# A change to a kernel

A Trainium2 kernel in Tile. Each change is traced through the code before it is run; then its result is given, and at the end why.

## The reference

~~~python
import numpy as np
import jax
import jax.numpy as jnp
def _softmax(x, axis=-1):
    return jax.nn.softmax(x, axis=axis)
def _gelu(x):
    return jax.nn.gelu(x, approximate=True)
def _silu(x):
    return jax.nn.silu(x)
def _sigmoid(x):
    return jax.nn.sigmoid(x)
def _layernorm(x, axis=-1, eps=1e-05):
    m = jnp.mean(x, axis=axis, keepdims=True)
    v = jnp.var(x, axis=axis, keepdims=True)
    return (x - m) / jnp.sqrt(v + eps)
def _scatter_add(tgt, idx, src, axis=0):
    return tgt.at[idx].add(src)
def _segment_sum(src, seg, n):
    return jax.ops.segment_sum(src, seg, n)
kernel_name = 'mk_seq_postln_d1_jaxref_r8_642313'
def setup_inputs(seed: int=0):
    np.random.seed(seed)
    _w = jnp.asarray
    def _L0_attn_setup():
        import jax, jax.numpy as jnp
        import numpy as np
        D_MODEL = 128
        NUM_HEADS = 16
        HEAD_DIM = D_MODEL // NUM_HEADS
        ALPHA = 1.0
        key = jax.random.key(seed)
        ks = jax.random.split(key, 9)
        B, T, D = (2, 256, D_MODEL)
        s = 1.0 / np.sqrt(D)
        inp = {'x': jax.random.normal(ks[0], (B, T, D), dtype=jnp.float32), 'Wq': jax.random.uniform(ks[1], (D, D), jnp.float32, -s, s), 'bq': jax.random.uniform(ks[2], (D,), jnp.float32, -s, s), 'Wk': jax.random.uniform(ks[3], (D, D), jnp.float32, -s, s), 'bk': jax.random.uniform(ks[4], (D,), jnp.float32, -s, s), 'Wv': jax.random.uniform(ks[5], (D, D), jnp.float32, -s, s), 'bv': jax.random.uniform(ks[6], (D,), jnp.float32, -s, s), 'Wo': jax.random.uniform(ks[7], (D, D), jnp.float32, -s, s), 'bo': jax.random.uniform(ks[8], (D,), jnp.float32, -s, s)}
        return inp
    _L0_attn_in = _L0_attn_setup()
    def _L0_ffn_setup():
        import jax, jax.numpy as jnp
        import numpy as np
        D_IN, D_HID = (128, 512)
        def _ternary(key, shape):
            return jax.random.randint(key, shape, -1, 2).astype(jnp.float32)
        def _tlin(x, w, s):
            return jnp.einsum('bsi,oi->bso', x, w) * s
        key = jax.random.key(seed)
        ks = jax.random.split(key, 12)
        inv = lambda fan: 1.0 / np.sqrt(fan).astype(np.float32)
        return {'x': jax.random.normal(ks[0], (4, 256, D_IN), dtype=jnp.float32), 'w1_w': _ternary(ks[1], (D_HID, D_IN)), 'w1_s': jax.random.uniform(ks[2], (D_HID,), dtype=jnp.float32) * inv(D_IN), 'w2_w': _ternary(ks[3], (D_HID, D_IN)), 'w2_s': jax.random.uniform(ks[4], (D_HID,), dtype=jnp.float32) * inv(D_IN), 'h1_w': _ternary(ks[5], (D_HID, D_HID)), 'h1_s': jax.random.uniform(ks[6], (D_HID,), dtype=jnp.float32) * inv(D_HID), 'h2_w': _ternary(ks[7], (D_HID, D_HID)), 'h2_s': jax.random.uniform(ks[8], (D_HID,), dtype=jnp.float32) * inv(D_HID), 'w3_w': _ternary(ks[9], (D_IN, D_HID)), 'w3_s': jax.random.uniform(ks[10], (D_IN,), dtype=jnp.float32) * inv(D_HID)}
    _L0_ffn_in = _L0_ffn_setup()
    _d = {'L0_attn_x': _L0_attn_in['x'], 'L0_attn_Wq': _L0_attn_in['Wq'], 'L0_attn_bq': _L0_attn_in['bq'], 'L0_attn_Wk': _L0_attn_in['Wk'], 'L0_attn_bk': _L0_attn_in['bk'], 'L0_attn_Wv': _L0_attn_in['Wv'], 'L0_attn_bv': _L0_attn_in['bv'], 'L0_attn_Wo': _L0_attn_in['Wo'], 'L0_attn_bo': _L0_attn_in['bo'], 'L0_ffn_w1_w': _L0_ffn_in['w1_w'], 'L0_ffn_w1_s': _L0_ffn_in['w1_s'], 'L0_ffn_w2_w': _L0_ffn_in['w2_w'], 'L0_ffn_w2_s': _L0_ffn_in['w2_s'], 'L0_ffn_h1_w': _L0_ffn_in['h1_w'], 'L0_ffn_h1_s': _L0_ffn_in['h1_s'], 'L0_ffn_h2_w': _L0_ffn_in['h2_w'], 'L0_ffn_h2_s': _L0_ffn_in['h2_s'], 'L0_ffn_w3_w': _L0_ffn_in['w3_w'], 'L0_ffn_w3_s': _L0_ffn_in['w3_s']}
    _x0 = _d['L0_attn_x']
    _d['L0_attn_x'] = jax.random.normal(jax.random.fold_in(jax.random.key(seed), 1), (32, 256, 128), dtype=_x0.dtype)
    del _x0
    return _d
def reference(L0_attn_x, L0_attn_Wq, L0_attn_bq, L0_attn_Wk, L0_attn_bk, L0_attn_Wv, L0_attn_bv, L0_attn_Wo, L0_attn_bo, L0_ffn_w1_w, L0_ffn_w1_s, L0_ffn_w2_w, L0_ffn_w2_s, L0_ffn_h1_w, L0_ffn_h1_s, L0_ffn_h2_w, L0_ffn_h2_s, L0_ffn_w3_w, L0_ffn_w3_s):
    def _L0_attn_ref(x, Wq, bq, Wk, bk, Wv, bv, Wo, bo):
        import jax, jax.numpy as jnp
        import numpy as np
        D_MODEL = 128
        NUM_HEADS = 16
        HEAD_DIM = D_MODEL // NUM_HEADS
        ALPHA = 1.0
        B, T, D = x.shape
        H, hd = (NUM_HEADS, HEAD_DIM)
        def split_heads(y):
            return y.reshape(B, T, H, hd).transpose(0, 2, 1, 3)
        Q = split_heads(x @ Wq.T + bq)
        K = split_heads(x @ Wk.T + bk)
        V = split_heads(x @ Wv.T + bv)
        scores = jnp.einsum('bhid,bhjd->bhij', Q, K) / jnp.sqrt(jnp.float32(hd))
        t = jnp.arange(T)
        delta = t[:, None] - t[None, :]
        causal_mask = delta < 0
        decay = jnp.where(causal_mask, 0.0, -delta.astype(jnp.float32) ** ALPHA)
        scores = jnp.where(causal_mask, -jnp.inf, scores) + decay
        attn = jax.nn.softmax(scores, axis=-1)
        out = jnp.einsum('bhij,bhjd->bhid', attn, V)
        out = out.transpose(0, 2, 1, 3).reshape(B, T, D)
        return out @ Wo.T + bo
    def _L0_ffn_ref(x, w1_w, w1_s, w2_w, w2_s, h1_w, h1_s, h2_w, h2_s, w3_w, w3_s):
        import jax, jax.numpy as jnp
        import numpy as np
        D_IN, D_HID = (128, 512)
        def _ternary(key, shape):
            return jax.random.randint(key, shape, -1, 2).astype(jnp.float32)
        def _tlin(x, w, s):
            return jnp.einsum('bsi,oi->bso', x, w) * s
        h = jax.nn.silu(_tlin(x, w1_w, w1_s)) * _tlin(x, w2_w, w2_s)
        h = jax.nn.gelu(_tlin(h, h1_w, h1_s), approximate=False)
        h = jax.nn.gelu(_tlin(h, h2_w, h2_s), approximate=False)
        return _tlin(h, w3_w, w3_s)
    x = L0_attn_x
    x = _layernorm(x + _L0_attn_ref(x, L0_attn_Wq, L0_attn_bq, L0_attn_Wk, L0_attn_bk, L0_attn_Wv, L0_attn_bv, L0_attn_Wo, L0_attn_bo), axis=-1)
    x = _layernorm(x + _L0_ffn_ref(x, L0_ffn_w1_w, L0_ffn_w1_s, L0_ffn_w2_w, L0_ffn_w2_s, L0_ffn_h1_w, L0_ffn_h1_s, L0_ffn_h2_w, L0_ffn_h2_s, L0_ffn_w3_w, L0_ffn_w3_s), axis=-1)
    return x
_drawn_inputs = setup_inputs
def setup_inputs(seed=0):
    import zlib
    import numpy as np
    out = dict(_drawn_inputs(seed))
    spreads = {}
    factors = {'L0_attn_bq': 8.0,
     'L0_attn_bk': 8.0,
     'L0_ffn_w1_w': 8.0,
     'L0_ffn_w1_s': 8.0,
     'L0_ffn_w2_w': 8.0,
     'L0_ffn_w2_s': 8.0,
     'L0_ffn_h1_w': 8.0,
     'L0_ffn_h1_s': 8.0,
     'L0_ffn_h2_w': 8.0,
     'L0_ffn_h2_s': 8.0,
     'L0_ffn_w3_w': 8.0,
     'L0_ffn_w3_s': 8.0}
    for name, (base, spread) in spreads.items():
        noise = np.random.default_rng([zlib.crc32(name.encode()), seed]).standard_normal(out[name].shape)
        drawn = base * np.exp(spread * noise) if base else spread * noise
        out[name] = jnp.asarray(drawn.astype(out[name].dtype))
    for name, factor in factors.items():
        out[name] = (out[name] * factor).astype(out[name].dtype)
    return out
~~~

## The kernel

This version passes the check below.

~~~python
from contextlib import ExitStack
import concourse.bass as bass
import concourse.tile as tile
from concourse import mybir
from concourse.masks import make_identity
from concourse._compat import with_exitstack
F32 = mybir.dt.float32
F32R = mybir.dt.float32r
BF16 = mybir.dt.bfloat16
AF = mybir.ActivationFunctionType
ALU = mybir.AluOpType
AX = mybir.AxisListType
PSUM = bass.MemoryType.PSUM
P = 128
B, T, D = 32, 256, 128
H, HD = 16, 8
W = 8
LATER, EXTRA, ROWS1, ROWS2 = 52, 60, 62, 64
G, C = 4, 4
HID = 512
KC = HID // P
NPAIR = B // 2
TOK = 2 * T
NT = TOK // P
BIG = -(2.0**100)
EPS = 1e-5
@with_exitstack
def tile_attn_ffn(
    ctx: ExitStack,
    tc: tile.TileContext,
    x: bass.AP,
    wqT: bass.AP,
    wkT: bass.AP,
    wvT: bass.AP,
    woT: bass.AP,
    bq: bass.AP,
    bk: bass.AP,
    bv: bass.AP,
    bo: bass.AP,
    w1T: bass.AP,
    w2T: bass.AP,
    h1T: bass.AP,
    h2T: bass.AP,
    w3T: bass.AP,
    s1: bass.AP,
    s2: bass.AP,
    sh1: bass.AP,
    sh2: bass.AP,
    s3: bass.AP,
    out: bass.AP,
):
    nc = tc.nc
    const = ctx.enter_context(tc.tile_pool(name="const", bufs=1))
    xv = x.rearrange("(n t p) d -> n p t d", t=NT, p=P)
    ov = out.rearrange("(n t p) d -> n p t d", t=NT, p=P)
    enter = ctx.enter_context
    xpool = enter(tc.tile_pool(name="xin", bufs=4))
    stats = enter(tc.tile_pool(name="stats", bufs=3))
    xtp = enter(tc.tile_pool(name="xtp", bufs=2))
    hlp = enter(tc.tile_pool(name="hlp", bufs=1))
    mp = enter(tc.tile_pool(name="mp", bufs=2))
    def load_x(n):
        t = xpool.tile([P, NT, D], F32, name=f"x_{n}", tag="x")
        nc.sync.dma_start(out=t, in_=xv[n])
        return t
    xs = {0: load_x(0)}
    ident = const.tile([P, P], F32, name="ident")
    make_identity(nc, ident)
    ident_b = const.tile([P, P], BF16, name="ident_b")
    nc.vector.tensor_copy(ident_b, ident)
    half = const.tile([P, NT], F32, name="half")
    nc.gpsimd.memset(half, -0.5)
    qs = [const.tile([P, W, TOK], F32R, name=f"qs{i}") for i in range(2)]
    ks = [const.tile([P, W, TOK], F32R, name=f"ks{i}") for i in range(2)]
    wq_sb = const.tile([P, D], F32, name="wq_sb")
    wk_sb = const.tile([P, D], F32, name="wk_sb")
    bq_sb = const.tile([P, 1], F32, name="bq_sb")
    bk_sb = const.tile([P, 1], F32, name="bk_sb")
    wv_sb = const.tile([P, D], F32, name="wv_sb")
    bv_sb = const.tile([P, D], F32, name="bv_sb")
    wo_sb = const.tile([P, D], F32, name="wo_sb")
    bo_sb = const.tile([P, D], F32, name="bo_sb")
    tri_q = const.tile([P, P], BF16, name="tri_q")
    sctx = ctx.enter_context(ExitStack())
    setup = sctx.enter_context(tc.tile_pool(name="setup", bufs=1))
    raws = []
    for src, nm in ((wqT, "q"), (wkT, "k")):
        raw = setup.tile([P, D], F32, name=f"raw{nm}")
        nc.scalar.dma_start(out=raw, in_=src)
        raws.append(raw)
    for dst, src in ((bq_sb, bq), (bk_sb, bk)):
        for p in range(2):
            nc.scalar.dma_start(
                out=dst[64 * p : 64 * p + 64, :],
                in_=src.rearrange("(f p) d e -> p d e f", p=2)[p],
            )
    nc.scalar.dma_start(out=wv_sb, in_=wvT)
    nc.scalar.dma_start(out=bv_sb, in_=bv.to_broadcast([P, D]))
    nc.scalar.dma_start(out=bo_sb, in_=bo.to_broadcast([P, D]))
    for a in range(G):
        nc.scalar.dma_start(
            out=wo_sb[C * HD * a : C * HD * (a + 1), :],
            in_=woT[:, :, a, :].rearrange("c d o -> (c d) o"),
        )
    for raw, dst in zip(raws, (wq_sb, wk_sb)):
        nc.vector.tensor_copy(
            dst.rearrange("i (p d g) -> i p d g", p=2, g=W),
            raw.rearrange("i (g p d) -> i p d g", p=2, g=W),
        )
    nc.vector.tensor_scalar(wq_sb, wq_sb, HD**-0.5, None, ALU.mult)
    nc.vector.tensor_scalar(bq_sb, bq_sb, HD**-0.5, None, ALU.mult)
    def numbers(rows, step, nm):
        t = setup.tile([rows, TOK], F32, name=nm)
        nc.gpsimd.iota(
            t, pattern=[[0, 2], [step, T]], base=0, channel_multiplier=0,
            allow_small_or_imprecise_dtypes=True,
        )
        return t
    qrows, krows = numbers(2 * W, -1, "minus_i"), numbers(4 * W, 1, "j")
    nc.gpsimd.affine_select(
        out=qrows, in_=qrows, pattern=[[0, TOK]], base=-W, channel_multiplier=1,
        compare_op=ALU.is_ge, fill=1.0,
    )
    nc.gpsimd.affine_select(
        out=krows, in_=krows, pattern=[[0, TOK]], base=W - 1, channel_multiplier=-1,
        compare_op=ALU.is_ge, fill=1.0,
    )
    def within(value, lo, hi, nm):
        t = setup.tile([W, TOK], F32, name=nm)
        nc.gpsimd.memset(t, value)
        nc.gpsimd.affine_select(
            out=t, in_=t, pattern=[[0, 2], [1, T]], base=-lo, channel_multiplier=0,
            compare_op=ALU.is_ge, fill=0.0,
        )
        nc.gpsimd.affine_select(
            out=t, in_=t, pattern=[[0, 2], [-1, T]], base=hi, channel_multiplier=0,
            compare_op=ALU.is_ge, fill=0.0,
        )
        return t
    early = [within(1.0, P * h, P * h + 63, f"early{h}") for h in range(2)]
    late = [within(BIG, P * h + 64, P * h + 127, f"late{h}") for h in range(2)]
    def stack_constants(i, eng):
        nc.vector.memset(qs[i].bitcast(F32), 0.0)
        nc.gpsimd.memset(ks[i].bitcast(F32), 0.0)
        for p in range(2):
            for dst, rows, k in ((qs[i], qrows, 2), (ks[i], krows, 4)):
                at = 64 * p + EXTRA
                nc.sync.dma_start(out=dst[at : at + k, :, :].bitcast(F32), in_=rows)
            for h in range(2):
                at = 64 * p + LATER + h
                for dst, row in ((qs[i], early[h]), (ks[i], late[h])):
                    eng.dma_start(out=dst[at : at + 1, :, :].bitcast(F32), in_=row)
    stack_constants(0, nc.scalar)
    zero = setup.tile([P, P], F32, name="zero")
    nc.gpsimd.memset(zero, 0.0)
    tr = setup.tile([P, P], F32, name="tr")
    nc.gpsimd.affine_select(
        out=tr, in_=zero, pattern=[[-1, P]], base=0, channel_multiplier=1,
        compare_op=ALU.is_ge, fill=BIG,
    )
    nc.vector.tensor_copy(tri_q, tr)
    vaug = []
    for i in range(2):
        t = const.tile([P, NT, H, 32], F32, name=f"vaug{i}")
        nc.gpsimd.memset(t, 0.0)
        nc.gpsimd.memset(t[:, :, :, HD : HD + 1], 1.0)
        vaug.append(t)
    w1_sb = const.tile([P, HID], F32, name="w1_sb")
    w2_sb = const.tile([P, HID], F32, name="w2_sb")
    h1_sb = const.tile([P, KC, HID], F32, name="h1_sb")
    h2_sb = const.tile([P, KC, HID], F32, name="h2_sb")
    w3_sb = const.tile([P, KC, D], F32, name="w3_sb")
    s3_sb = const.tile([P, D], F32, name="s3_sb")
    sc = {}
    nc.gpsimd.dma_start(out=w1_sb, in_=w1T)
    nc.gpsimd.dma_start(out=w2_sb, in_=w2T)
    for nm, src in (("s1", s1), ("s2", s2), ("sh1", sh1), ("sh2", sh2)):
        sc[nm] = const.tile([P, KC], F32, name=nm)
        nc.gpsimd.dma_start(out=sc[nm], in_=src)
    nc.gpsimd.dma_start(out=s3_sb, in_=s3.to_broadcast([P, D]))
    nc.gpsimd.dma_start(out=h1_sb, in_=h1T.rearrange("(k p) o -> p k o", p=P))
    nc.gpsimd.dma_start(out=h2_sb, in_=h2T.rearrange("(k p) o -> p k o", p=P))
    nc.gpsimd.dma_start(out=w3_sb, in_=w3T.rearrange("(k p) o -> p k o", p=P))
    for k in range(KC):
        nc.gpsimd.tensor_tensor(w3_sb[:, k, :], w3_sb[:, k, :], s3_sb, ALU.mult)
    def layernorm(y, dst, nm):
        st = stats.tile([P, NT, 6], F32, name=f"st{nm}", tag="st")
        mv = stats.tile([P, NT, 2], F32, name=f"mv{nm}", tag="mv")
        rs = stats.tile([P, NT], F32, name=f"rs{nm}", tag="rs")
        for t in range(NT):
            nc.vector.bn_stats(st[:, t, :], y[:, t, :])
        for t in range(NT):
            nc.vector.bn_aggr(mv[:, t, :], st[:, t, :])
        nc.vector.tensor_scalar(rs, mv[:, :, 1], EPS, None, ALU.add)
        nc.gpsimd.tensor_tensor(rs, rs, half, ALU.pow)
        for t in range(NT):
            nc.vector.tensor_scalar(
                dst[:, t, :], y[:, t, :], mv[:, t, 0:1], rs[:, t : t + 1], ALU.subtract, ALU.mult
            )
    ps_s1 = enter(tc.tile_pool(name="ps_s1", bufs=1, space=PSUM))
    ps_s2 = enter(tc.tile_pool(name="ps_s2", bufs=1, space=PSUM))
    ps_w = enter(tc.tile_pool(name="ps_w", bufs=4, space=PSUM))
    def work(nm):
        return ps_w.tile([P, 512], F32, name=nm, tag="work")
    pin = tc.keep_in_program_order
    def mm(*args, **kw):
        return pin(nc.tensor.matmul(*args, **kw))
    def transpose(*args):
        return pin(nc.tensor.transpose(*args))
    def act(*args, **kw):
        return pin(nc.scalar.activation(*args, **kw))
    def act_copy(*args):
        return pin(nc.scalar.copy(*args))
    pairs = {}
    def halves(n, ps, bias, nm):
        hi = hlp.tile([P, TOK], F32R, name=f"{nm}hi_{n}", tag=f"{nm}hi")
        act(hi, ps, AF.Identity, bias=bias)
        lo = hlp.tile([P, TOK], F32R, name=f"{nm}lo_{n}", tag=f"{nm}lo")
        nc.vector.scalar_tensor_tensor(
            lo, ps, bias, hi.bitcast(F32), ALU.add, ALU.subtract
        )
        return hi, lo
    def stack(n):
        for nm, order in (("q", (0, 0, 1, 1)), ("k", (0, 1, 0, 1))):
            for r, part in enumerate(order):
                nc.sync.dma_start(
                    out=pairs[n][nm][r::W, :, :].bitcast(F32),
                    in_=pairs[n][nm + "s"][part].bitcast(F32),
                )
    def project(n):
        xn = xs[n]
        if n + 1 < NPAIR:
            xs[n + 1] = load_x(n + 1)
        pt = work(f"pxT_{n}")
        for t in range(NT):
            transpose(pt[:, t * P : (t + 1) * P], xn[:, t, :], ident)
        xT = xtp.tile([P, TOK], F32, name=f"xT_{n}", tag="xT")
        nc.vector.tensor_copy(xT, pt)
        for t in range(NT):
            nc.gpsimd.tensor_tensor(xn[:, t, :], xn[:, t, :], bo_sb, ALU.add)
        yield
        pq = work(f"pq_{n}")
        mm(pq, lhsT=wq_sb, rhs=xT, start=True, stop=True)
        q = halves(n, pq, bq_sb, "q")
        yield
        pk = work(f"pk_{n}")
        mm(pk, lhsT=wk_sb, rhs=xT, start=True, stop=True)
        k = halves(n, pk, bk_sb, "k")
        m = mp.tile([P, 2, 2, H], F32, name=f"m_{n}", tag="m")
        pairs[n] = dict(
            q=qs[n % 2], k=ks[n % 2], qs=q, ks=k, m=m, xT=xT, xb=xs.pop(n)
        )
    def project_values(n):
        xT, v = pairs[n]["xT"], vaug[n % 2]
        pairs[n]["v"] = v
        pv = work(f"pv_{n}")
        for t in range(NT):
            mm(
                pv[:, t * D : (t + 1) * D], lhsT=xT[:, t * P : (t + 1) * P], rhs=wv_sb,
                start=True, stop=True,
            )
        for t in range(NT):
            nc.vector.tensor_tensor(
                v[:, t, :, 0:HD],
                pv[:, t * D : (t + 1) * D].rearrange("p (h d) -> p h d", d=HD),
                bv_sb.rearrange("p (h d) -> p h d", d=HD),
                ALU.add,
            )
    def mask(s, width):
        mm(
            s, lhsT=ident_b, rhs=tri_q.unsqueeze(1).to_broadcast([P, width, P]),
            start=False, stop=True,
        )
    def row_maxima(n, i):
        q, k, m = (pairs[n][w] for w in "qkm")
        mv = m.rearrange("i b c (p g) -> i p g b c", p=2)
        a, part = divmod(i, 3)
        if part < 2:
            g = 2 * a + part
            s = ps_s1.tile([P, 2, 2, T], F32, name=f"s1_{n}_{g}", tag="s1")
            for b in range(2):
                for p in range(2):
                    rows = slice(64 * p, 64 * p + ROWS1)
                    mm(
                        s[:, p, b, :], lhsT=q[rows, g, b * T + P : (b + 1) * T],
                        rhs=k[rows, g, b * T : (b + 1) * T], start=(b == 0), stop=False,
                    )
            for p in range(2):
                mask(s[:, p, :, P:T], 2)
            nc.vector.tensor_reduce(mv[:, :, g, :, 1], s, AX.X, ALU.max, negate=True)
            return
        s = ps_s1.tile([P, 2, 2, 2, P], F32, name=f"s1_{n}_{a}d", tag="s1")
        for h in range(2):
            for b in range(2):
                for p in range(2):
                    rows = slice(64 * p, 64 * p + ROWS1)
                    i0 = b * T
                    mm(
                        s[:, p, h, b, :], lhsT=q[rows, 2 * a + h, i0 : i0 + P],
                        rhs=k[rows, 2 * a + h, i0 : i0 + P],
                        start=(h == 0 and b == 0), stop=False,
                    )
        for p in range(2):
            mask(s[:, p].rearrange("i h b j -> i (h b) j"), 4)
        nc.vector.tensor_reduce(
            mv[:, :, 2 * a : 2 * a + 2, :, 0], s, AX.X, ALU.max, negate=True
        )
    def maxima_to_rows(n):
        q, m = pairs[n]["q"], pairs[n]["m"]
        pm = work(f"pm_{n}")
        for t in range(NT):
            transpose(pm[0:H, t * P : (t + 1) * P], m[:, t // 2, t % 2, :], ident)
        hi = mp.tile([H, TOK], F32R, name=f"mhi_{n}", tag="mhi")
        act_copy(hi, pm[0:H, :])
        lo = mp.tile([H, TOK], F32R, name=f"mlo_{n}", tag="mlo")
        nc.vector.tensor_tensor(lo, pm[0:H, :], hi.bitcast(F32), ALU.subtract)
        for p in range(2):
            for r, part in enumerate((hi, lo)):
                at = 64 * p + ROWS1 + r
                nc.sync.dma_start(
                    out=q[at : at + 1, :, :].bitcast(F32),
                    in_=part[W * p : W * (p + 1), :].bitcast(F32),
                )
    def weigh(n, i):
        q, k = (pairs[n][w] for w in "qk")
        a, part = divmod(i, 3)
        es = pairs[n].setdefault(("e", a), [])
        if part < 2:
            g = 2 * a + part
            s = ps_s2.tile([P, 2, 2, T], F32, name=f"s2_{n}_{g}", tag="s2")
            for b in range(2):
                for p in range(2):
                    rows = slice(64 * p, 64 * p + ROWS2)
                    mm(
                        s[:, p, b, :], lhsT=k[rows, g, b * T : b * T + P],
                        rhs=q[rows, g, b * T : (b + 1) * T], start=(b == 0), stop=(b == 1),
                    )
            e = ep.tile([P, 2, 2, T], F32, name=f"e_{n}_{g}", tag="e")
            on_diagonal = e[:, :, :, 0:P].rearrange("j p b i -> j (p b) i")
        else:
            s = ps_s2.tile([P, 2, 2, 2, P], F32, name=f"s2_{n}_{a}d", tag="s2")
            for h in range(2):
                for b in range(2):
                    for p in range(2):
                        rows = slice(64 * p, 64 * p + ROWS2)
                        j0 = b * T + P
                        mm(
                            s[:, p, h, b, :], lhsT=k[rows, 2 * a + h, j0 : j0 + P],
                            rhs=q[rows, 2 * a + h, j0 : j0 + P],
                            start=(h == 0 and b == 0), stop=(h == 1 and b == 1),
                        )
            e = ep.tile([P, 2, 2, 2, P], F32, name=f"e_{n}_{a}d", tag="e")
            on_diagonal = e.rearrange("j p h b i -> j (p h b) i")
        act(e, s, AF.Exp)
        nc.gpsimd.affine_select(
            out=on_diagonal, in_=on_diagonal, pattern=[[0, on_diagonal.shape[1]], [1, P]],
            base=0, channel_multiplier=-1, compare_op=ALU.is_ge, fill=0.0,
        )
        es.append(e)
    def outputs(n, a):
        v = pairs[n]["v"]
        *first, second = pairs[n][("e", a)]
        pa = work(f"pa_{n}_{a}").rearrange("c (b i) -> c b i", b=2)
        for b in range(2):
            for jc in range(2):
                for c in range(C):
                    h, p = c // 2, c % 2
                    mm(
                        pa[32 * c : 32 * (c + 1), b, jc * P :],
                        lhsT=v[:, 2 * b + jc, C * a + c, :],
                        rhs=second[:, p, h, b, :] if jc else first[h][:, p, b, :],
                        start=(jc == 0), stop=(jc == 1), tile_position=(0, 32 * c),
                    )
            if b == 0:
                yield
        oT = op.tile([P, TOK], F32, name=f"oT_{n}_{a}", tag="oT")
        act_copy(oT, pa.rearrange("c b i -> c (b i)"))
        yield
        if a == 0:
            pairs[n]["on"] = op.tile([P, NT, D], F32, name=f"on_{n}", tag="on", bufs=1)
        on = pairs[n]["on"]
        po = work(f"pt_{n}_{a}").rearrange("i (t c d) -> i t c d", t=NT, c=C)
        for t in range(NT):
            transpose(po[:, t].rearrange("i c d -> i (c d)"), oT[:, t * P : (t + 1) * P], ident)
        rec = mp.tile([P, NT, C, 1], F32, name=f"rec_{n}_{a}", tag="rec")
        nc.vector.reciprocal(rec, po[:, :, :, HD : HD + 1])
        nc.vector.tensor_tensor(
            on[:, :, C * HD * a : C * HD * (a + 1)].rearrange("i t (c d) -> i t c d", d=HD),
            po[:, :, :, 0:HD], rec.to_broadcast([P, NT, C, HD]), ALU.mult,
        )
    def finish(n):
        on = pairs[n]["on"]
        pt = work(f"pon_{n}")
        for t in range(NT):
            transpose(pt[:, t * P : (t + 1) * P], on[:, t, :], ident)
        onT = op.tile([P, TOK], F32, name=f"onT_{n}", tag="onT", bufs=1)
        nc.vector.tensor_copy(onT, pt)
        yield
        po = work(f"po_{n}")
        for t in range(NT):
            mm(
                po[:, t * D : (t + 1) * D], lhsT=onT[:, t * P : (t + 1) * P], rhs=wo_sb,
                start=True, stop=True,
            )
        y = yp.tile([P, NT, D], F32, name=f"y_{n}", tag="y")
        nc.vector.tensor_tensor(
            y, po.rearrange("p (t d) -> p t d", d=D), pairs[n]["xb"], ALU.add
        )
        x1 = x1p.tile([P, NT, D], F32, name=f"x1_{n}", tag="x1")
        layernorm(y, x1, f"a_{n}")
        pairs[n] = dict(x1=x1)
    def turn(n):
        pt = work(f"px1T_{n}")
        for t in range(NT):
            transpose(pt[:, t * P : (t + 1) * P], pairs[n]["x1"][:, t, :], ident)
        x1T = xtp.tile([P, TOK], F32, name=f"x1T_{n}", tag="x1T")
        nc.vector.tensor_copy(x1T, pt)
        pairs[n]["x1T"] = x1T
    def feed(n):
        x1T = pairs[n]["x1T"]
        h0 = hp.tile([P, KC, TOK], F32, name=f"h0_{n}", tag="even")
        for o in range(KC):
            cols = slice(o * P, (o + 1) * P)
            pa = work(f"pw1_{n}_{o}")
            mm(pa, lhsT=w1_sb[:, cols], rhs=x1T, start=True, stop=True)
            pb = work(f"pw2_{n}_{o}")
            mm(pb, lhsT=w2_sb[:, cols], rhs=x1T, start=True, stop=True)
            sg = gp.tile([P, TOK], F32, name=f"sg_{n}_{o}", tag="sg")
            act(sg, pa, AF.Silu, scale=sc["s1"][:, o : o + 1])
            nc.vector.scalar_tensor_tensor(
                h0[:, o, :], pb, sc["s2"][:, o : o + 1], sg, ALU.mult, ALU.mult
            )
            yield
        h = h0
        for w, s, nm in ((h1_sb, sc["sh1"], "odd"), (h2_sb, sc["sh2"], "even")):
            got = hp.tile([P, KC, TOK], F32, name=f"h{nm}_{n}", tag=nm)
            for o in range(KC):
                ph = work(f"p{nm}_{n}_{o}")
                for k in range(KC):
                    mm(
                        ph, lhsT=w[:, k, o * P : (o + 1) * P], rhs=h[:, k, :],
                        start=(k == 0), stop=(k == KC - 1),
                    )
                act(got[:, o, :], ph, AF.Gelu, scale=s[:, o : o + 1])
                yield
            h = got
        po = work(f"pw3_{n}").rearrange("p (t d) -> p t d", d=D)
        for t in range(NT):
            for k in range(KC):
                mm(
                    po[:, t, :], lhsT=h[:, k, t * P : (t + 1) * P], rhs=w3_sb[:, k, :],
                    start=(k == 0), stop=(k == KC - 1),
                )
        pairs[n]["po"] = po
    def settle(n):
        y = yp.tile([P, NT, D], F32, name=f"y2_{n}", tag="y")
        nc.vector.tensor_tensor(y, pairs[n]["po"], pairs[n]["x1"], ALU.add)
        z = yp.tile([P, NT, D], F32, name=f"z_{n}", tag="z")
        layernorm(y, z, f"f_{n}")
        nc.sync.dma_start(out=ov[n], in_=z)
        del pairs[n]
    def run(gen):
        for _ in gen:
            pass
    for n in range(2):
        if n:
            stack_constants(1, nc.sync)
        run(project(n))
        stack(n)
        project_values(n)
    sctx.close()
    ep = enter(tc.tile_pool(name="ep", bufs=6))
    op = enter(tc.tile_pool(name="op", bufs=2))
    yp = enter(tc.tile_pool(name="yp", bufs=2))
    x1p = enter(tc.tile_pool(name="x1p", bufs=3))
    gp = enter(tc.tile_pool(name="gp", bufs=2))
    hp = enter(tc.tile_pool(name="hp", bufs=1))
    for i in range(3 * G):
        row_maxima(0, i)
    maxima_to_rows(0)
    for n in range(NPAIR):
        side = iter(())
        ahead = project(n + 2) if n + 2 < NPAIR else iter(())
        for i in range(3 * G):
            weigh(n, i)
            if n + 1 < NPAIR:
                row_maxima(n + 1, i)
            next(side, None)
            if n and i == 8:
                turn(n - 1)
            if n > 1 and i == 1:
                settle(n - 2)
            if i in (5, 7, 9):
                next(ahead, None)
            if i % 3 == 2:
                run(side)
                side = outputs(n, i // 3)
        run(ahead)
        if n + 2 < NPAIR:
            stack(n + 2)
        def rest():
            yield from side
            yield
            if n + 1 < NPAIR:
                maxima_to_rows(n + 1)
                yield
            if n + 2 < NPAIR:
                project_values(n + 2)
                yield
            yield from finish(n)
        due = rest()
        for _ in feed(n - 1) if n else ():
            next(due, None)
        run(due)
    settle(NPAIR - 2)
    turn(NPAIR - 1)
    run(feed(NPAIR - 1))
    settle(NPAIR - 1)
def kernel(**inputs):
    import numpy as np
    import concourse.bacc as bacc
    from concourse.bass_utils import run_bass_kernel_spmd as run
    a = {k.split("_", 1)[1]: np.asarray(v) for k, v in inputs.items()}
    def heads(w):
        w = w.reshape(G, C, HD, *w.shape[1:])
        return w.transpose(1, 2, 0, *range(3, w.ndim))
    def scale(s):
        return s.reshape(KC, P).T
    ins = {
        "x": a["attn_x"].reshape(B * T, D),
        "wqT": a["attn_Wq"].T,
        "wkT": a["attn_Wk"].T,
        "wvT": a["attn_Wv"].T,
        "woT": heads(a["attn_Wo"].T),
        "bq": heads(a["attn_bq"]),
        "bk": heads(a["attn_bk"]),
        "bv": a["attn_bv"].reshape(1, D),
        "bo": a["attn_bo"].reshape(1, D),
        "w1T": a["ffn_w1_w"].T,
        "w2T": a["ffn_w2_w"].T,
        "h1T": a["ffn_h1_w"].T,
        "h2T": a["ffn_h2_w"].T,
        "w3T": a["ffn_w3_w"].T,
        "s1": scale(a["ffn_w1_s"]),
        "s2": scale(a["ffn_w2_s"]),
        "sh1": scale(a["ffn_h1_s"]),
        "sh2": scale(a["ffn_h2_s"]),
        "s3": a["ffn_w3_s"].reshape(1, D),
    }
    nc = bacc.Bacc("TRN2", target_bir_lowering=False, num_devices=1)
    arrays, args = {}, []
    for name, v in ins.items():
        v = np.ascontiguousarray(v)
        arrays[f"in_{name}_dram"] = v
        args.append(
            nc.dram_tensor(
                f"in_{name}_dram", v.shape, mybir.dt.from_np(v.dtype), kind="ExternalInput"
            ).ap()
        )
    args.append(nc.dram_tensor("out_dram", (B * T, D), F32, kind="ExternalOutput").ap())
    with tile.TileContext(nc) as tc:
        tile_attn_ffn(tc, *args)
    r = run(nc, [arrays], core_ids=[0])
    return r.results[0]["out_dram"].reshape(B, T, D)
~~~

## The check

Each version is built for the chip and then run in the instruction-level simulator with its race detector on. The run must end, and the outputs must be finite and agree with the reference within bounds. A version can fail by a data race, a semaphore race, a deadlock, NaN or inf, wrong values, a read of memory that it has not written, or a refusal by the build. The simulator fills memory that was never written with NaN and refuses most reads of bytes that still belong to an earlier tile. Tile gives a tile its slot at its first write; tiles of one tag take their slots in the order in which the code first writes them, while other ready work may be reordered; a deadlock over slots is found when the kernel is built. The race detector takes semaphore waits and drains, with what follows from them, as order. Queue order serves between TensorE's matmuls and transposes, except in the row-tile case below; on another engine it does not order a compute instruction's write after an earlier compute instruction's read, whatever the distance. It also counts as data races, when nothing orders them, two engines on one PSUM bank and 32-partition quadrant, reads included; two matmuls from different row tiles of one tiling mode into one bank and quadrant; and two Pool instructions in which different Q7 cores both read or both write the same 16 partitions, the cores being counted from each operand's start partition. A wait on an engine's compute instruction covers its earlier compute instructions. Most reads of SBUF or PSUM bytes last written under another tensor's name are refused, padding included.

## Change 1, to the kernel above

~~~diff
--- before.py
+++ after.py
@@ -24,6 +24,12 @@
 NT = TOK // P
 BIG = -(2.0**100)
 EPS = 1e-5
+class InOrder:
+    def __init__(self, tc, engine):
+        self.tc, self.engine = tc, engine
+    def __getattr__(self, name):
+        call = getattr(self.engine, name)
+        return lambda *args, **kw: self.tc.keep_in_program_order(call(*args, **kw))
 @with_exitstack
 def tile_attn_ffn(
     ctx: ExitStack,
@@ -50,6 +56,7 @@
     out: bass.AP,
 ):
     nc = tc.nc
+    pe, vec, act, sp = (InOrder(tc, e) for e in (nc.tensor, nc.vector, nc.scalar, nc.sync))
     const = ctx.enter_context(tc.tile_pool(name="const", bufs=1))
     xv = x.rearrange("(n t p) d -> n p t d", t=NT, p=P)
     ov = out.rearrange("(n t p) d -> n p t d", t=NT, p=P)
@@ -61,17 +68,19 @@
     mp = enter(tc.tile_pool(name="mp", bufs=2))
     def load_x(n):
         t = xpool.tile([P, NT, D], F32, name=f"x_{n}", tag="x")
-        nc.sync.dma_start(out=t, in_=xv[n])
+        sp.dma_start(out=t, in_=xv[n])
         return t
     xs = {0: load_x(0)}
     ident = const.tile([P, P], F32, name="ident")
     make_identity(nc, ident)
     ident_b = const.tile([P, P], BF16, name="ident_b")
-    nc.vector.tensor_copy(ident_b, ident)
+    vec.tensor_copy(ident_b, ident)
     half = const.tile([P, NT], F32, name="half")
     nc.gpsimd.memset(half, -0.5)
+    nothing = const.tile([P, 1], F32, name="nothing")
     qs = [const.tile([P, W, TOK], F32R, name=f"qs{i}") for i in range(2)]
     ks = [const.tile([P, W, TOK], F32R, name=f"ks{i}") for i in range(2)]
+    vec.memset(qs[0].bitcast(F32), 0.0)
     wq_sb = const.tile([P, D], F32, name="wq_sb")
     wk_sb = const.tile([P, D], F32, name="wk_sb")
     bq_sb = const.tile([P, 1], F32, name="bq_sb")
@@ -86,29 +95,29 @@
     raws = []
     for src, nm in ((wqT, "q"), (wkT, "k")):
         raw = setup.tile([P, D], F32, name=f"raw{nm}")
-        nc.scalar.dma_start(out=raw, in_=src)
+        act.dma_start(out=raw, in_=src)
         raws.append(raw)
     for dst, src in ((bq_sb, bq), (bk_sb, bk)):
         for p in range(2):
-            nc.scalar.dma_start(
+            act.dma_start(
                 out=dst[64 * p : 64 * p + 64, :],
                 in_=src.rearrange("(f p) d e -> p d e f", p=2)[p],
             )
-    nc.scalar.dma_start(out=wv_sb, in_=wvT)
-    nc.scalar.dma_start(out=bv_sb, in_=bv.to_broadcast([P, D]))
-    nc.scalar.dma_start(out=bo_sb, in_=bo.to_broadcast([P, D]))
+    act.dma_start(out=wv_sb, in_=wvT)
+    act.dma_start(out=bv_sb, in_=bv.to_broadcast([P, D]))
+    act.dma_start(out=bo_sb, in_=bo.to_broadcast([P, D]))
     for a in range(G):
-        nc.scalar.dma_start(
+        act.dma_start(
             out=wo_sb[C * HD * a : C * HD * (a + 1), :],
             in_=woT[:, :, a, :].rearrange("c d o -> (c d) o"),
         )
     for raw, dst in zip(raws, (wq_sb, wk_sb)):
-        nc.vector.tensor_copy(
+        vec.tensor_copy(
             dst.rearrange("i (p d g) -> i p d g", p=2, g=W),
             raw.rearrange("i (g p d) -> i p d g", p=2, g=W),
         )
-    nc.vector.tensor_scalar(wq_sb, wq_sb, HD**-0.5, None, ALU.mult)
-    nc.vector.tensor_scalar(bq_sb, bq_sb, HD**-0.5, None, ALU.mult)
+    vec.tensor_scalar(wq_sb, wq_sb, HD**-0.5, None, ALU.mult)
+    vec.tensor_scalar(bq_sb, bq_sb, HD**-0.5, None, ALU.mult)
     def numbers(rows, step, nm):
         t = setup.tile([rows, TOK], F32, name=nm)
         nc.gpsimd.iota(
@@ -139,18 +148,14 @@
         return t
     early = [within(1.0, P * h, P * h + 63, f"early{h}") for h in range(2)]
     late = [within(BIG, P * h + 64, P * h + 127, f"late{h}") for h in range(2)]
-    def stack_constants(i, eng):
-        nc.vector.memset(qs[i].bitcast(F32), 0.0)
-        nc.gpsimd.memset(ks[i].bitcast(F32), 0.0)
+    def stack_constants(dst, rows, each, eng):
         for p in range(2):
-            for dst, rows, k in ((qs[i], qrows, 2), (ks[i], krows, 4)):
-                at = 64 * p + EXTRA
-                nc.sync.dma_start(out=dst[at : at + k, :, :].bitcast(F32), in_=rows)
+            at = 64 * p + EXTRA
+            eng.dma_start(out=dst[at : at + rows.shape[0] // W, :, :].bitcast(F32), in_=rows)
             for h in range(2):
                 at = 64 * p + LATER + h
-                for dst, row in ((qs[i], early[h]), (ks[i], late[h])):
-                    eng.dma_start(out=dst[at : at + 1, :, :].bitcast(F32), in_=row)
-    stack_constants(0, nc.scalar)
+                eng.dma_start(out=dst[at : at + 1, :, :].bitcast(F32), in_=each[h])
+    stack_constants(qs[0], qrows, early, sp)
     zero = setup.tile([P, P], F32, name="zero")
     nc.gpsimd.memset(zero, 0.0)
     tr = setup.tile([P, P], F32, name="tr")
@@ -158,7 +163,6 @@
         out=tr, in_=zero, pattern=[[-1, P]], base=0, channel_multiplier=1,
         compare_op=ALU.is_ge, fill=BIG,
     )
-    nc.vector.tensor_copy(tri_q, tr)
     vaug = []
     for i in range(2):
         t = const.tile([P, NT, H, 32], F32, name=f"vaug{i}")
@@ -188,13 +192,13 @@
         mv = stats.tile([P, NT, 2], F32, name=f"mv{nm}", tag="mv")
         rs = stats.tile([P, NT], F32, name=f"rs{nm}", tag="rs")
         for t in range(NT):
-            nc.vector.bn_stats(st[:, t, :], y[:, t, :])
-        for t in range(NT):
-            nc.vector.bn_aggr(mv[:, t, :], st[:, t, :])
-        nc.vector.tensor_scalar(rs, mv[:, :, 1], EPS, None, ALU.add)
+            vec.bn_stats(st[:, t, :], y[:, t, :])
+        for t in range(NT):
+            vec.bn_aggr(mv[:, t, :], st[:, t, :])
+        vec.tensor_scalar(rs, mv[:, :, 1], EPS, None, ALU.add)
         nc.gpsimd.tensor_tensor(rs, rs, half, ALU.pow)
         for t in range(NT):
-            nc.vector.tensor_scalar(
+            vec.tensor_scalar(
                 dst[:, t, :], y[:, t, :], mv[:, t, 0:1], rs[:, t : t + 1], ALU.subtract, ALU.mult
             )
     ps_s1 = enter(tc.tile_pool(name="ps_s1", bufs=1, space=PSUM))
@@ -202,28 +206,21 @@
     ps_w = enter(tc.tile_pool(name="ps_w", bufs=4, space=PSUM))
     def work(nm):
         return ps_w.tile([P, 512], F32, name=nm, tag="work")
-    pin = tc.keep_in_program_order
-    def mm(*args, **kw):
-        return pin(nc.tensor.matmul(*args, **kw))
-    def transpose(*args):
-        return pin(nc.tensor.transpose(*args))
-    def act(*args, **kw):
-        return pin(nc.scalar.activation(*args, **kw))
-    def act_copy(*args):
-        return pin(nc.scalar.copy(*args))
     pairs = {}
+    def prepare(func):
+        act.activation(nothing, half[:, 0:1], func)
     def halves(n, ps, bias, nm):
         hi = hlp.tile([P, TOK], F32R, name=f"{nm}hi_{n}", tag=f"{nm}hi")
-        act(hi, ps, AF.Identity, bias=bias)
+        act.activation(hi, ps, AF.Identity, bias=bias)
         lo = hlp.tile([P, TOK], F32R, name=f"{nm}lo_{n}", tag=f"{nm}lo")
-        nc.vector.scalar_tensor_tensor(
+        vec.scalar_tensor_tensor(
             lo, ps, bias, hi.bitcast(F32), ALU.add, ALU.subtract
         )
         return hi, lo
     def stack(n):
         for nm, order in (("q", (0, 0, 1, 1)), ("k", (0, 1, 0, 1))):
             for r, part in enumerate(order):
-                nc.sync.dma_start(
+                sp.dma_start(
                     out=pairs[n][nm][r::W, :, :].bitcast(F32),
                     in_=pairs[n][nm + "s"][part].bitcast(F32),
                 )
@@ -233,18 +230,18 @@
             xs[n + 1] = load_x(n + 1)
         pt = work(f"pxT_{n}")
         for t in range(NT):
-            transpose(pt[:, t * P : (t + 1) * P], xn[:, t, :], ident)
+            pe.transpose(pt[:, t * P : (t + 1) * P], xn[:, t, :], ident)
         xT = xtp.tile([P, TOK], F32, name=f"xT_{n}", tag="xT")
-        nc.vector.tensor_copy(xT, pt)
+        vec.tensor_copy(xT, pt)
         for t in range(NT):
             nc.gpsimd.tensor_tensor(xn[:, t, :], xn[:, t, :], bo_sb, ALU.add)
         yield
         pq = work(f"pq_{n}")
-        mm(pq, lhsT=wq_sb, rhs=xT, start=True, stop=True)
+        pe.matmul(pq, lhsT=wq_sb, rhs=xT, start=True, stop=True)
         q = halves(n, pq, bq_sb, "q")
         yield
         pk = work(f"pk_{n}")
-        mm(pk, lhsT=wk_sb, rhs=xT, start=True, stop=True)
+        pe.matmul(pk, lhsT=wk_sb, rhs=xT, start=True, stop=True)
         k = halves(n, pk, bk_sb, "k")
         m = mp.tile([P, 2, 2, H], F32, name=f"m_{n}", tag="m")
         pairs[n] = dict(
@@ -255,69 +252,69 @@
         pairs[n]["v"] = v
         pv = work(f"pv_{n}")
         for t in range(NT):
-            mm(
+            pe.matmul(
                 pv[:, t * D : (t + 1) * D], lhsT=xT[:, t * P : (t + 1) * P], rhs=wv_sb,
                 start=True, stop=True,
             )
         for t in range(NT):
-            nc.vector.tensor_tensor(
+            vec.tensor_tensor(
                 v[:, t, :, 0:HD],
                 pv[:, t * D : (t + 1) * D].rearrange("p (h d) -> p h d", d=HD),
                 bv_sb.rearrange("p (h d) -> p h d", d=HD),
                 ALU.add,
             )
     def mask(s, width):
-        mm(
+        pe.matmul(
             s, lhsT=ident_b, rhs=tri_q.unsqueeze(1).to_broadcast([P, width, P]),
             start=False, stop=True,
         )
-    def row_maxima(n, i):
+    def row_maxima(n, i, pool, tag):
         q, k, m = (pairs[n][w] for w in "qkm")
         mv = m.rearrange("i b c (p g) -> i p g b c", p=2)
         a, part = divmod(i, 3)
         if part < 2:
             g = 2 * a + part
-            s = ps_s1.tile([P, 2, 2, T], F32, name=f"s1_{n}_{g}", tag="s1")
+            s = pool.tile([P, 2, 2, T], F32, name=f"s1_{n}_{g}", tag=tag)
             for b in range(2):
                 for p in range(2):
                     rows = slice(64 * p, 64 * p + ROWS1)
-                    mm(
+                    pe.matmul(
                         s[:, p, b, :], lhsT=q[rows, g, b * T + P : (b + 1) * T],
                         rhs=k[rows, g, b * T : (b + 1) * T], start=(b == 0), stop=False,
                     )
             for p in range(2):
                 mask(s[:, p, :, P:T], 2)
-            nc.vector.tensor_reduce(mv[:, :, g, :, 1], s, AX.X, ALU.max, negate=True)
+            vec.tensor_reduce(mv[:, :, g, :, 1], s, AX.X, ALU.max, negate=True)
             return
-        s = ps_s1.tile([P, 2, 2, 2, P], F32, name=f"s1_{n}_{a}d", tag="s1")
+        s = pool.tile([P, 2, 2, 2, P], F32, name=f"s1_{n}_{a}d", tag=tag)
         for h in range(2):
             for b in range(2):
                 for p in range(2):
                     rows = slice(64 * p, 64 * p + ROWS1)
                     i0 = b * T
-                    mm(
+                    pe.matmul(
                         s[:, p, h, b, :], lhsT=q[rows, 2 * a + h, i0 : i0 + P],
                         rhs=k[rows, 2 * a + h, i0 : i0 + P],
                         start=(h == 0 and b == 0), stop=False,
                     )
         for p in range(2):
             mask(s[:, p].rearrange("i h b j -> i (h b) j"), 4)
-        nc.vector.tensor_reduce(
+        vec.tensor_reduce(
             mv[:, :, 2 * a : 2 * a + 2, :, 0], s, AX.X, ALU.max, negate=True
         )
     def maxima_to_rows(n):
         q, m = pairs[n]["q"], pairs[n]["m"]
         pm = work(f"pm_{n}")
         for t in range(NT):
-            transpose(pm[0:H, t * P : (t + 1) * P], m[:, t // 2, t % 2, :], ident)
+            pe.transpose(pm[0:H, t * P : (t + 1) * P], m[:, t // 2, t % 2, :], ident)
         hi = mp.tile([H, TOK], F32R, name=f"mhi_{n}", tag="mhi")
-        act_copy(hi, pm[0:H, :])
+        act.copy(hi, pm[0:H, :])
         lo = mp.tile([H, TOK], F32R, name=f"mlo_{n}", tag="mlo")
-        nc.vector.tensor_tensor(lo, pm[0:H, :], hi.bitcast(F32), ALU.subtract)
+        vec.tensor_tensor(lo, pm[0:H, :], hi.bitcast(F32), ALU.subtract)
         for p in range(2):
             for r, part in enumerate((hi, lo)):
                 at = 64 * p + ROWS1 + r
-                nc.sync.dma_start(
+                sp.dma_start(
                     out=q[at : at + 1, :, :].bitcast(F32),
                     in_=part[W * p : W * (p + 1), :].bitcast(F32),
                 )
@@ -331,7 +328,7 @@
             for b in range(2):
                 for p in range(2):
                     rows = slice(64 * p, 64 * p + ROWS2)
-                    mm(
+                    pe.matmul(
                         s[:, p, b, :], lhsT=k[rows, g, b * T : b * T + P],
                         rhs=q[rows, g, b * T : (b + 1) * T], start=(b == 0), stop=(b == 1),
                     )
@@ -344,14 +341,14 @@
                     for p in range(2):
                         rows = slice(64 * p, 64 * p + ROWS2)
                         j0 = b * T + P
-                        mm(
+                        pe.matmul(
                             s[:, p, h, b, :], lhsT=k[rows, 2 * a + h, j0 : j0 + P],
                             rhs=q[rows, 2 * a + h, j0 : j0 + P],
                             start=(h == 0 and b == 0), stop=(h == 1 and b == 1),
                         )
             e = ep.tile([P, 2, 2, 2, P], F32, name=f"e_{n}_{a}d", tag="e")
             on_diagonal = e.rearrange("j p h b i -> j (p h b) i")
-        act(e, s, AF.Exp)
+        act.activation(e, s, AF.Exp)
         nc.gpsimd.affine_select(
             out=on_diagonal, in_=on_diagonal, pattern=[[0, on_diagonal.shape[1]], [1, P]],
             base=0, channel_multiplier=-1, compare_op=ALU.is_ge, fill=0.0,
@@ -365,7 +362,7 @@
             for jc in range(2):
                 for c in range(C):
                     h, p = c // 2, c % 2
-                    mm(
+                    pe.matmul(
                         pa[32 * c : 32 * (c + 1), b, jc * P :],
                         lhsT=v[:, 2 * b + jc, C * a + c, :],
                         rhs=second[:, p, h, b, :] if jc else first[h][:, p, b, :],
@@ -374,17 +371,17 @@
             if b == 0:
                 yield
         oT = op.tile([P, TOK], F32, name=f"oT_{n}_{a}", tag="oT")
-        act_copy(oT, pa.rearrange("c b i -> c (b i)"))
+        act.copy(oT, pa.rearrange("c b i -> c (b i)"))
         yield
         if a == 0:
             pairs[n]["on"] = op.tile([P, NT, D], F32, name=f"on_{n}", tag="on", bufs=1)
         on = pairs[n]["on"]
         po = work(f"pt_{n}_{a}").rearrange("i (t c d) -> i t c d", t=NT, c=C)
         for t in range(NT):
-            transpose(po[:, t].rearrange("i c d -> i (c d)"), oT[:, t * P : (t + 1) * P], ident)
+            pe.transpose(po[:, t].rearrange("i c d -> i (c d)"), oT[:, t * P : (t + 1) * P], ident)
         rec = mp.tile([P, NT, C, 1], F32, name=f"rec_{n}_{a}", tag="rec")
-        nc.vector.reciprocal(rec, po[:, :, :, HD : HD + 1])
-        nc.vector.tensor_tensor(
+        vec.reciprocal(rec, po[:, :, :, HD : HD + 1])
+        vec.tensor_tensor(
             on[:, :, C * HD * a : C * HD * (a + 1)].rearrange("i t (c d) -> i t c d", d=HD),
             po[:, :, :, 0:HD], rec.to_broadcast([P, NT, C, HD]), ALU.mult,
         )
@@ -392,18 +389,18 @@
         on = pairs[n]["on"]
         pt = work(f"pon_{n}")
         for t in range(NT):
-            transpose(pt[:, t * P : (t + 1) * P], on[:, t, :], ident)
+            pe.transpose(pt[:, t * P : (t + 1) * P], on[:, t, :], ident)
         onT = op.tile([P, TOK], F32, name=f"onT_{n}", tag="onT", bufs=1)
-        nc.vector.tensor_copy(onT, pt)
+        vec.tensor_copy(onT, pt)
         yield
         po = work(f"po_{n}")
         for t in range(NT):
-            mm(
+            pe.matmul(
                 po[:, t * D : (t + 1) * D], lhsT=onT[:, t * P : (t + 1) * P], rhs=wo_sb,
                 start=True, stop=True,
             )
         y = yp.tile([P, NT, D], F32, name=f"y_{n}", tag="y")
-        nc.vector.tensor_tensor(
+        vec.tensor_tensor(
             y, po.rearrange("p (t d) -> p t d", d=D), pairs[n]["xb"], ALU.add
         )
         x1 = x1p.tile([P, NT, D], F32, name=f"x1_{n}", tag="x1")
@@ -412,9 +409,9 @@
     def turn(n):
         pt = work(f"px1T_{n}")
         for t in range(NT):
-            transpose(pt[:, t * P : (t + 1) * P], pairs[n]["x1"][:, t, :], ident)
+            pe.transpose(pt[:, t * P : (t + 1) * P], pairs[n]["x1"][:, t, :], ident)
         x1T = xtp.tile([P, TOK], F32, name=f"x1T_{n}", tag="x1T")
-        nc.vector.tensor_copy(x1T, pt)
+        vec.tensor_copy(x1T, pt)
         pairs[n]["x1T"] = x1T
     def feed(n):
         x1T = pairs[n]["x1T"]
@@ -422,50 +419,61 @@
         for o in range(KC):
             cols = slice(o * P, (o + 1) * P)
             pa = work(f"pw1_{n}_{o}")
-            mm(pa, lhsT=w1_sb[:, cols], rhs=x1T, start=True, stop=True)
+            pe.matmul(pa, lhsT=w1_sb[:, cols], rhs=x1T, start=True, stop=True)
             pb = work(f"pw2_{n}_{o}")
-            mm(pb, lhsT=w2_sb[:, cols], rhs=x1T, start=True, stop=True)
+            pe.matmul(pb, lhsT=w2_sb[:, cols], rhs=x1T, start=True, stop=True)
             sg = gp.tile([P, TOK], F32, name=f"sg_{n}_{o}", tag="sg")
-            act(sg, pa, AF.Silu, scale=sc["s1"][:, o : o + 1])
-            nc.vector.scalar_tensor_tensor(
+            act.activation(sg, pa, AF.Silu, scale=sc["s1"][:, o : o + 1])
+            vec.scalar_tensor_tensor(
                 h0[:, o, :], pb, sc["s2"][:, o : o + 1], sg, ALU.mult, ALU.mult
             )
             yield
+        prepare(AF.Gelu)
         h = h0
         for w, s, nm in ((h1_sb, sc["sh1"], "odd"), (h2_sb, sc["sh2"], "even")):
             got = hp.tile([P, KC, TOK], F32, name=f"h{nm}_{n}", tag=nm)
             for o in range(KC):
                 ph = work(f"p{nm}_{n}_{o}")
                 for k in range(KC):
-                    mm(
+                    pe.matmul(
                         ph, lhsT=w[:, k, o * P : (o + 1) * P], rhs=h[:, k, :],
                         start=(k == 0), stop=(k == KC - 1),
                     )
-                act(got[:, o, :], ph, AF.Gelu, scale=s[:, o : o + 1])
+                act.activation(got[:, o, :], ph, AF.Gelu, scale=s[:, o : o + 1])
                 yield
             h = got
+        prepare(AF.Exp)
         po = work(f"pw3_{n}").rearrange("p (t d) -> p t d", d=D)
         for t in range(NT):
             for k in range(KC):
-                mm(
+                pe.matmul(
                     po[:, t, :], lhsT=h[:, k, t * P : (t + 1) * P], rhs=w3_sb[:, k, :],
                     start=(k == 0), stop=(k == KC - 1),
                 )
         pairs[n]["po"] = po
     def settle(n):
         y = yp.tile([P, NT, D], F32, name=f"y2_{n}", tag="y")
-        nc.vector.tensor_tensor(y, pairs[n]["po"], pairs[n]["x1"], ALU.add)
+        vec.tensor_tensor(y, pairs[n]["po"], pairs[n]["x1"], ALU.add)
         z = yp.tile([P, NT, D], F32, name=f"z_{n}", tag="z")
         layernorm(y, z, f"f_{n}")
-        nc.sync.dma_start(out=ov[n], in_=z)
+        sp.dma_start(out=ov[n], in_=z)
         del pairs[n]
     def run(gen):
         for _ in gen:
             pass
     for n in range(2):
         if n:
-            stack_constants(1, nc.sync)
-        run(project(n))
+            vec.tensor_copy(tri_q, tr)
+            vec.memset(qs[1].bitcast(F32), 0.0)
+            vec.memset(ks[1].bitcast(F32), 0.0)
+            stack_constants(qs[1], qrows, early, sp)
+            stack_constants(ks[1], krows, late, sp)
+        ahead = project(n)
+        next(ahead)
+        if n == 0:
+            vec.memset(ks[0].bitcast(F32), 0.0)
+            stack_constants(ks[0], krows, late, nc.gpsimd)
+        run(ahead)
         stack(n)
         project_values(n)
     sctx.close()
@@ -476,7 +484,7 @@
     gp = enter(tc.tile_pool(name="gp", bufs=2))
     hp = enter(tc.tile_pool(name="hp", bufs=1))
     for i in range(3 * G):
-        row_maxima(0, i)
+        row_maxima(0, i, *((ps_s1, "s1"), (ps_s2, "s2"))[i % 2])
     maxima_to_rows(0)
     for n in range(NPAIR):
         side = iter(())
@@ -484,7 +492,7 @@
         for i in range(3 * G):
             weigh(n, i)
             if n + 1 < NPAIR:
-                row_maxima(n + 1, i)
+                row_maxima(n + 1, i, ps_s1, "s1")
             next(side, None)
             if n and i == 8:
                 turn(n - 1)
@@ -508,6 +516,8 @@
                 project_values(n + 2)
                 yield
             yield from finish(n)
+        if n:
+            prepare(AF.Silu)
         due = rest()
         for _ in feed(n - 1) if n else ():
             next(due, None)
~~~

### Trace

1. The hunks, in order.
- `InOrder` wraps the PE, VectorE, ScalarE and SP calls in `keep_in_program_order`. VectorE instructions, SP DMAs and ACT-queue DMAs are newly pinned; GpSimd stays free.
- New const tile `nothing` [128, 1]; `vec.memset(qs[0])` moves to the top.
- The setup loads and weight copies are renamed only.
- `stack_constants(dst, rows, each, eng)` loses its memsets, and takes its row count from `rows.shape[0] // W`.
- The copy `tri_q <- tr` moves into the prologue loop at n = 1.
- `prepare(func)` writes `nothing` from `half[:, 0:1]`; it is called in `feed` (Gelu, Exp) and in the main loop (Silu).
- `row_maxima` takes a pool and tag; pair 0 alternates between `ps_s1`/"s1" and `ps_s2`/"s2".
- The prologue places the `ks[0]` memset (now on VectorE) and its constants (GpSimd queue) after the first yield of `project(0)`.

2. Row counts. `qrows` is `numbers(2 * W, ...)`, 16 rows, so 16 // 8 = 2; `krows` has 32 rows, so 4. These equal the old k values. For q the rows are 60–61 and 124–125; for k 60–63 and 124–127; the `LATER` rows are 52, 53, 116, 117. `qs` receives `qrows, early` and `ks` receives `krows, late` in all four calls.

3. Does a memset land after data it would erase? `stack` writes `[r::W]` for r = 0..3, partitions with index mod 8 in 0..3. The constants sit at residues 4 to 7, so they are disjoint from these.
- `qs[0]`: memset at the top, constants next, `stack(0)` later.
- `ks[0]`: `next(ahead)` runs `project(0)` only to the first yield, which touches `xn`, `pt` and `xT`. Then come the memset, the constants, `run(ahead)` and `stack(0)`.
- `qs[1]`, `ks[1]`: memsets, constants, then `project(1)` and `stack(1)`.
Every memset precedes its writers in the code and overlaps them, so Tile has a write-after-write edge for each. All 128 partitions of all four tiles are written before `row_maxima(0, 0)` reads rows 0–61 and 64–125. Rows 62–63 of q stay zero until `maxima_to_rows`.

4. The GpSimd DMA into `ks[0]`. Is it a cast? The destination is `.bitcast(F32)` and `krows`, `late` are F32, so it is a plain copy. The Trainium skill's "DMA: Bandwidth & Descriptors" allows plain copies from that queue. The longest one writes 4 partitions × 8 × 512 floats, in contiguous runs of 2 KiB: 32 runs, far from a descriptor limit. The sources are written by GpSimd's `iota`, `memset` and `affine_select`. Queue order does not cover that, but these are traced reads of pool tiles, for which Tile emits the waits.

5. `tri_q`. The writer is now in the n = 1 trip, before `sctx.close()`, so `tr` still owns its bytes. The first reader is `mask` in `row_maxima(0, 0)`, after the loop. Neither `project` nor `project_values` calls `mask`, so no read comes early.

6. `prepare`. `half` is written by `nc.gpsimd.memset(half, -0.5)` before any call. Silu, Gelu and Exp of −0.5 are finite. `nothing` is written by ScalarE only and never read; successive writes overlap on one tile and are tracked. Both operands are fp32 in SBUF, legal on ScalarE. In `feed` its neighbours are the last Silu and first Gelu, and the last Gelu and next Exp; it waits for the early memset and for the earlier write of `nothing`. It adds 32 bytes per partition at most.

7. PSUM for pair 0. Each s tile is 1024 fp32 = 4 KiB = 2 banks, in both shapes and both tags. The banks are 2 + 2 + 4 = 8, unchanged. Trips i = 0, 2, ..., 10 use "s1" and i = 1, 3, ..., 11 use "s2". Within a tile p = 0 fills the first bank and p = 1 the second, so row tiles stay apart and `start=(b == 0)` clears each bank once. Trip i + 2 waits for the `tensor_reduce` of trip i. `weigh(0, 0)` takes "s2" after the reduce of trip 11, which precedes it in the code. The reduce of trip i and the matmuls of trip i + 1 are in different banks.

8. Can pinning produce a deadlock? Every data edge points backwards in the code, so a cycle needs a tile whose first write waits for a slot released by a later instruction. Each tag is counted below.
- "x", 4 slots: x_k is last read in `finish(k)`. `project(n + 2)` in trip n loads x_{n+3}, with x_n, x_{n+1}, x_{n+2} live: exactly 4. It reuses the slot of x_{n−1}, released in trip n − 1.
- "xT", 2 slots: xT_{n+2} dies in `project_values(n + 2)` in the same trip.
- "qhi" and the other three, 1 slot each: `stack(n + 2)` reads them before `project(n + 3)` writes.
- "m", 2 slots: m_{n+1} is written in trip n and read in that trip's `rest`.
- "e", 6 slots: `weigh(3)` to `weigh(5)` each add one; `outputs(n, 0)` finishes its matmuls at i = 4, so at i = 5 at most 6 have been written, and `weigh(6)` reuses the slot of e_0.
- "x1", 3 slots: x1_n is written at the end of trip n, with x1_{n−1} live and x1_{n−2} released by `settle` at i = 1.
- "y", "z", "st", "mv", "rs", "rec", "on", "onT", "sg": readers follow at once or before the next write.
- "even", 1 slot: h0's readers are the h1 matmuls, all before the first Gelu of the second layer.

9. "work", 4 slots. `pw3_{n-1}` is held from the end of trip n until `settle(n - 1)` at i = 1 of trip n + 1; `side` is empty there, so no work tile intervenes. A `pa` of `outputs` lives across one yield, beside one of `pt` or `pq`, which are read at once. At the end, `side = outputs(n, 3)` has not started. In `feed`, `pa_3` opens after o = 0, `pw1` and `pw2` of o = 1 and o = 2 are consumed inside their step, and `act.copy(oT, ...)` follows o = 1. The peak is 3 open tiles. In the tail, `settle(14)` releases `pw3_14` before `turn(15)`. No slot waits on a later instruction.

10. Pinned SP order. In trip n, `stack(n + 2)` overwrites `qs[n % 2]` after `weigh(n, 11)` in the code, and `maxima_to_rows(n + 1)` writes the other buffer after `row_maxima(n + 1, 11)`. The SP waits are on earlier instructions. GpSimd is unpinned, and its instructions depend only on earlier code. The definition of `keep_in_program_order` is not printed, so its handling of a `dma_start` result is left out of the verdict.

11. Forecast. No fault follows from the printed lines: arithmetic is unchanged, every moved write precedes its first read, and no slot cycle exists under program order. The riskiest new access is the VectorE memset of `ks[0]` followed by GpSimd-queue DMAs, closed by `vec.memset(ks[0].bitcast(F32), 0.0)` standing before `stack_constants(ks[0], ...)` and `stack(n)`. The version should pass.

Verdict before the run: it passes the check (chance of passing: 80 in 100).

### Result

The version passed the check.

## Why change 1 passed

A near version produced NaN or inf:

~~~text
NonfiniteError: dt.float32@nothing_84_set:[[1, 128], [1, 1]]_acted has 128 nonfinite elements, 100%
~~~

From that version to this one:

~~~diff
--- before.py
+++ after.py
@@ -79,5 +79,4 @@
     nc.gpsimd.memset(half, -0.5)
     nothing = const.tile([P, 1], F32, name="nothing")
-    nc.gpsimd.memset(nothing, 0.0)
     qs = [const.tile([P, W, TOK], F32R, name=f"qs{i}") for i in range(2)]
     ks = [const.tile([P, W, TOK], F32R, name=f"ks{i}") for i in range(2)]
@@ -165,5 +164,4 @@
         compare_op=ALU.is_ge, fill=BIG,
     )
-    vec.tensor_copy(tri_q, tr)
     vaug = []
     for i in range(2):
@@ -211,5 +209,5 @@
     pairs = {}
     def prepare(func):
-        act.activation(nothing, nothing, func)
+        act.activation(nothing, half[:, 0:1], func)
     def halves(n, ps, bias, nm):
         hi = hlp.tile([P, TOK], F32R, name=f"{nm}hi_{n}", tag=f"{nm}hi")
@@ -466,4 +464,5 @@
     for n in range(2):
         if n:
+            vec.tensor_copy(tri_q, tr)
             vec.memset(qs[1].bitcast(F32), 0.0)
             vec.memset(ks[1].bitcast(F32), 0.0)
~~~

The weakest place is the new `prepare`, called again and again on the one tile `nothing`. `act.activation(nothing, half[:, 0:1], func)` keeps it right: the input is always −0.5 from `nc.gpsimd.memset(half, -0.5)`, so Silu, Gelu and Exp each give a finite value, and no call reads the result of another.

The near version had `act.activation(nothing, nothing, func)` after `nc.gpsimd.memset(nothing, 0.0)`, so each call read the result of the one before. From trip n = 1 the order is Silu, Gelu, Exp. By hand, the Exp results are 1, 1.75, 4.03, 52.2 and about 5e22. In the sixth round Silu and Gelu return that value almost unchanged, and Exp exceeds the fp32 limit of about 3.4e38. The message names `nothing_84_set` with 128 nonfinite elements, the whole [128, 1] tile. It does not name the call; the sixth Exp is likely.

The deciding rule comes from the message: a nonfinite activation result stops the simulator, even in a tile that reaches no output. On a chip only `prepare` read `nothing` in that version, so harm to the output is unlikely (not run).

The trace in hindsight. The forecast was right. Step 6 decided it: it found that `prepare` reads `half`, written once with −0.5, that the three functions are finite there, and that `nothing` is never read. The near version failed where that last fact did not hold. Three statements of the trace are false, and none affects the result. Step 9 puts the open `pa` of `outputs` beside `pt` or `pq`; it is open at i = 3 to 4, 6 to 7 and 9 to 10, its `act.copy` at i = 7 precedes `pq`, and the tile of `project` written beside it is `pk` at i = 9. Step 8 says that each tag is counted, but omits "x1T", "oT", "mhi", "mlo" and "odd". Step 6 makes the last Silu the neighbour of `prepare(AF.Gelu)`, but where `maxima_to_rows(n + 1)` runs, its `act.copy` stands between them. Step 10 left open how `keep_in_program_order`, whose definition is not printed, treats a `dma_start` result; the pass shows that the build accepts it. The pass also bears out the conclusion of steps 8 and 9 that no slot deadlock exists, which is found when the kernel is built, and, for the simulator only, the waits assumed in steps 3 and 4. Step 11 ranked the `ks[0]` memset as the riskiest access, while the near failure lay in `prepare`.

To carry over. When a change adds a dummy activation that is repeated in a loop, check that its input is a constant tile and not its own output. A chain through Exp can overflow within a few trips, and the simulator rejects the nonfinite result even though no output depends on it.
